# Reordering the TensorE steady-state step in `project`: the centring matmul moves behind the head projections and the output-gate matmuls

A Trainium2 kernel in raw Bass, reviewed for correctness before it was run.

## The reference

~~~python
import numpy as np
import jax
import jax.numpy as jnp
def _softmax(x, axis=-1):
    return jax.nn.softmax(x, axis=axis)
def _gelu(x):
    return jax.nn.gelu(x, approximate=True)
def _silu(x):
    return jax.nn.silu(x)
def _sigmoid(x):
    return jax.nn.sigmoid(x)
def _layernorm(x, axis=-1, eps=1e-05):
    m = jnp.mean(x, axis=axis, keepdims=True)
    v = jnp.var(x, axis=axis, keepdims=True)
    return (x - m) / jnp.sqrt(v + eps)
def _scatter_add(tgt, idx, src, axis=0):
    return tgt.at[idx].add(src)
def _segment_sum(src, seg, n):
    return jax.ops.segment_sum(src, seg, n)
kernel_name = 'mk_conv_preact_d4_conv_nhwc128_r2_569a6b'
def setup_inputs(seed: int=0):
    np.random.seed(seed)
    _w = jnp.asarray
    def _rec_inputs():
        import jax
        import jax.numpy as jnp
        _gk = jax.random.key(seed)
        x = -0.000125 + 0.9999 * jax.random.normal(jax.random.fold_in(_gk, 1), (1, 256, 256, 64), jnp.float32)
        return x
    x = _rec_inputs()
    def _L0_conv_setup():
        import jax, jax.numpy as jnp
        import numpy as np
        B, S, D, H = (1, 256, 64, 64)
        EPS = 1e-05
        def layernorm(x, g, b):
            mu = jnp.mean(x, axis=-1, keepdims=True)
            var = jnp.mean(jnp.square(x - mu), axis=-1, keepdims=True)
            return (x - mu) * jax.lax.rsqrt(var + EPS) * g + b
        key = jax.random.key(seed)
        ks = jax.random.split(key, 10)
        scale_d = 1.0 / np.sqrt(D)
        scale_h = 1.0 / np.sqrt(H)
        return {'x': jax.random.normal(ks[0], (B, S, S, D), dtype=jnp.float32), 'mask': jax.random.uniform(ks[1], (B, S, S), dtype=jnp.float32), 'norm_g': jnp.ones((D,), jnp.float32), 'norm_b': jnp.zeros((D,), jnp.float32), 'Wl': jax.random.normal(ks[2], (H, D), jnp.float32) * scale_d, 'Wr': jax.random.normal(ks[3], (H, D), jnp.float32) * scale_d, 'Wlg': jax.random.normal(ks[4], (H, D), jnp.float32) * scale_d, 'Wrg': jax.random.normal(ks[5], (H, D), jnp.float32) * scale_d, 'Wog': jax.random.normal(ks[6], (H, D), jnp.float32) * scale_d, 'out_norm_g': jnp.ones((H,), jnp.float32), 'out_norm_b': jnp.zeros((H,), jnp.float32), 'Wout': jax.random.normal(ks[7], (D, H), jnp.float32) * scale_h}
    _L0_conv_all = _L0_conv_setup()
    _L0_conv_in = {k: v for k, v in _L0_conv_all.items() if k in ('mask', 'norm_g', 'norm_b', 'Wl', 'Wr', 'Wlg', 'Wrg', 'Wog', 'out_norm_g', 'out_norm_b', 'Wout')}
    del _L0_conv_all
    def _L1_conv_setup():
        import jax, jax.numpy as jnp
        import numpy as np
        B, L, DIM, HID = (1, 256, 64, 64)
        EPS = 1e-05
        def layernorm(x, w, b):
            mu = jnp.mean(x, axis=-1, keepdims=True)
            var = jnp.var(x, axis=-1, keepdims=True)
            return (x - mu) * jax.lax.rsqrt(var + EPS) * w + b
        key = jax.random.key(seed)
        ks = jax.random.split(key, 12)
        s = 1.0 / np.sqrt(DIM)
        sh = 1.0 / np.sqrt(HID)
        x = jax.random.normal(ks[0], (B, L, L, DIM), dtype=jnp.float32)
        mask = (jax.random.uniform(ks[1], (B, L, L)) > 0.1).astype(jnp.float32)
        return {'x': x, 'mask': mask, 'norm_w': jnp.ones((DIM,), jnp.float32), 'norm_b': jnp.zeros((DIM,), jnp.float32), 'w_left': jax.random.uniform(ks[2], (HID, DIM), jnp.float32, -s, s), 'w_right': jax.random.uniform(ks[3], (HID, DIM), jnp.float32, -s, s), 'w_lgate': jax.random.uniform(ks[4], (HID, DIM), jnp.float32, -s, s), 'w_rgate': jax.random.uniform(ks[5], (HID, DIM), jnp.float32, -s, s), 'w_ogate': jax.random.uniform(ks[6], (HID, DIM), jnp.float32, -s, s), 'onorm_w': jnp.ones((HID,), jnp.float32), 'onorm_b': jnp.zeros((HID,), jnp.float32), 'w_out': jax.random.uniform(ks[7], (DIM, HID), jnp.float32, -sh, sh)}
    _L1_conv_all = _L1_conv_setup()
    _L1_conv_in = {k: v for k, v in _L1_conv_all.items() if k in ('mask', 'norm_w', 'norm_b', 'w_left', 'w_right', 'w_lgate', 'w_rgate', 'w_ogate', 'onorm_w', 'onorm_b', 'w_out')}
    del _L1_conv_all
    def _L2_conv_setup():
        import jax, jax.numpy as jnp
        import numpy as np
        EPS = 1e-05
        def _ln(x, g, b):
            m = jnp.mean(x, axis=-1, keepdims=True)
            v = jnp.var(x, axis=-1, keepdims=True)
            return (x - m) / jnp.sqrt(v + EPS) * g + b
        key = jax.random.key(seed)
        ks = jax.random.split(key, 16)
        B, N, CZ, C = (1, 256, 64, 16)
        s_cz = 1.0 / np.sqrt(CZ)
        s_c = 1.0 / np.sqrt(C)
        def lin(k, fan_in, shape):
            return jax.random.uniform(k, shape, jnp.float32, -1.0, 1.0) / np.sqrt(fan_in)
        return {'x': jax.random.normal(ks[0], (B, N, N, CZ), jnp.float32), 'Wa1': lin(ks[1], CZ, (CZ, C)), 'ba1': lin(ks[2], CZ, (C,)), 'Wa2': lin(ks[3], CZ, (CZ, C)), 'ba2': lin(ks[4], CZ, (C,)), 'Wb1': lin(ks[5], CZ, (CZ, C)), 'bb1': lin(ks[6], CZ, (C,)), 'Wb2': lin(ks[7], CZ, (CZ, C)), 'bb2': lin(ks[8], CZ, (C,)), 'ln2_g': jnp.ones((C,), jnp.float32), 'ln2_b': jnp.zeros((C,), jnp.float32), 'Wg': lin(ks[9], CZ, (CZ, CZ)), 'bg': lin(ks[10], CZ, (CZ,)), 'Wz': lin(ks[11], C, (C, CZ)), 'bz': lin(ks[12], C, (CZ,))}
    _L2_conv_all = _L2_conv_setup()
    _L2_conv_in = {k: v for k, v in _L2_conv_all.items() if k in ('Wa1', 'ba1', 'Wa2', 'ba2', 'Wb1', 'bb1', 'Wb2', 'bb2', 'ln2_g', 'ln2_b', 'Wg', 'bg', 'Wz', 'bz')}
    del _L2_conv_all
    def _L3_conv_setup():
        import jax, jax.numpy as jnp
        import numpy as np
        B, L, D, C = (1, 256, 64, 64)
        def _layernorm(x, w, b, eps=1e-05):
            mu = jnp.mean(x, axis=-1, keepdims=True)
            var = jnp.var(x, axis=-1, keepdims=True)
            return (x - mu) * jax.lax.rsqrt(var + eps) * w + b
        key = jax.random.key(seed)
        ks = jax.random.split(key, 12)
        s = 0.05
        f32 = jnp.float32
        return {'z': jax.random.normal(ks[0], (B, L, L, D), f32), 'ln_in_w': jnp.ones((D,), f32), 'ln_in_b': jnp.zeros((D,), f32), 'Wga': jax.random.normal(ks[1], (D, C), f32) * s, 'bga': jnp.zeros((C,), f32), 'Wla': jax.random.normal(ks[2], (D, C), f32) * s, 'bla': jnp.zeros((C,), f32), 'Wgb': jax.random.normal(ks[3], (D, C), f32) * s, 'bgb': jnp.zeros((C,), f32), 'Wlb': jax.random.normal(ks[4], (D, C), f32) * s, 'blb': jnp.zeros((C,), f32), 'ln_o_w': jnp.ones((C,), f32), 'ln_o_b': jnp.zeros((C,), f32), 'Wgo': jax.random.normal(ks[5], (D, D), f32) * s, 'bgo': jnp.zeros((D,), f32), 'Wlo': jax.random.normal(ks[6], (C, D), f32) * s, 'blo': jnp.zeros((D,), f32)}
    _L3_conv_all = _L3_conv_setup()
    _L3_conv_in = {k: v for k, v in _L3_conv_all.items() if k in ('ln_in_w', 'ln_in_b', 'Wga', 'bga', 'Wla', 'bla', 'Wgb', 'bgb', 'Wlb', 'blb', 'ln_o_w', 'ln_o_b', 'Wgo', 'bgo', 'Wlo', 'blo')}
    del _L3_conv_all
    return {'x': x, 'L0_conv_mask': _L0_conv_in['mask'], 'L0_conv_norm_g': _L0_conv_in['norm_g'], 'L0_conv_norm_b': _L0_conv_in['norm_b'], 'L0_conv_Wl': _L0_conv_in['Wl'], 'L0_conv_Wr': _L0_conv_in['Wr'], 'L0_conv_Wlg': _L0_conv_in['Wlg'], 'L0_conv_Wrg': _L0_conv_in['Wrg'], 'L0_conv_Wog': _L0_conv_in['Wog'], 'L0_conv_out_norm_g': _L0_conv_in['out_norm_g'], 'L0_conv_out_norm_b': _L0_conv_in['out_norm_b'], 'L0_conv_Wout': _L0_conv_in['Wout'], 'L1_conv_mask': _L1_conv_in['mask'], 'L1_conv_norm_w': _L1_conv_in['norm_w'], 'L1_conv_norm_b': _L1_conv_in['norm_b'], 'L1_conv_w_left': _L1_conv_in['w_left'], 'L1_conv_w_right': _L1_conv_in['w_right'], 'L1_conv_w_lgate': _L1_conv_in['w_lgate'], 'L1_conv_w_rgate': _L1_conv_in['w_rgate'], 'L1_conv_w_ogate': _L1_conv_in['w_ogate'], 'L1_conv_onorm_w': _L1_conv_in['onorm_w'], 'L1_conv_onorm_b': _L1_conv_in['onorm_b'], 'L1_conv_w_out': _L1_conv_in['w_out'], 'L2_conv_Wa1': _L2_conv_in['Wa1'], 'L2_conv_ba1': _L2_conv_in['ba1'], 'L2_conv_Wa2': _L2_conv_in['Wa2'], 'L2_conv_ba2': _L2_conv_in['ba2'], 'L2_conv_Wb1': _L2_conv_in['Wb1'], 'L2_conv_bb1': _L2_conv_in['bb1'], 'L2_conv_Wb2': _L2_conv_in['Wb2'], 'L2_conv_bb2': _L2_conv_in['bb2'], 'L2_conv_ln2_g': _L2_conv_in['ln2_g'], 'L2_conv_ln2_b': _L2_conv_in['ln2_b'], 'L2_conv_Wg': _L2_conv_in['Wg'], 'L2_conv_bg': _L2_conv_in['bg'], 'L2_conv_Wz': _L2_conv_in['Wz'], 'L2_conv_bz': _L2_conv_in['bz'], 'L3_conv_ln_in_w': _L3_conv_in['ln_in_w'], 'L3_conv_ln_in_b': _L3_conv_in['ln_in_b'], 'L3_conv_Wga': _L3_conv_in['Wga'], 'L3_conv_bga': _L3_conv_in['bga'], 'L3_conv_Wla': _L3_conv_in['Wla'], 'L3_conv_bla': _L3_conv_in['bla'], 'L3_conv_Wgb': _L3_conv_in['Wgb'], 'L3_conv_bgb': _L3_conv_in['bgb'], 'L3_conv_Wlb': _L3_conv_in['Wlb'], 'L3_conv_blb': _L3_conv_in['blb'], 'L3_conv_ln_o_w': _L3_conv_in['ln_o_w'], 'L3_conv_ln_o_b': _L3_conv_in['ln_o_b'], 'L3_conv_Wgo': _L3_conv_in['Wgo'], 'L3_conv_bgo': _L3_conv_in['bgo'], 'L3_conv_Wlo': _L3_conv_in['Wlo'], 'L3_conv_blo': _L3_conv_in['blo']}
def reference(x, L0_conv_mask, L0_conv_norm_g, L0_conv_norm_b, L0_conv_Wl, L0_conv_Wr, L0_conv_Wlg, L0_conv_Wrg, L0_conv_Wog, L0_conv_out_norm_g, L0_conv_out_norm_b, L0_conv_Wout, L1_conv_mask, L1_conv_norm_w, L1_conv_norm_b, L1_conv_w_left, L1_conv_w_right, L1_conv_w_lgate, L1_conv_w_rgate, L1_conv_w_ogate, L1_conv_onorm_w, L1_conv_onorm_b, L1_conv_w_out, L2_conv_Wa1, L2_conv_ba1, L2_conv_Wa2, L2_conv_ba2, L2_conv_Wb1, L2_conv_bb1, L2_conv_Wb2, L2_conv_bb2, L2_conv_ln2_g, L2_conv_ln2_b, L2_conv_Wg, L2_conv_bg, L2_conv_Wz, L2_conv_bz, L3_conv_ln_in_w, L3_conv_ln_in_b, L3_conv_Wga, L3_conv_bga, L3_conv_Wla, L3_conv_bla, L3_conv_Wgb, L3_conv_bgb, L3_conv_Wlb, L3_conv_blb, L3_conv_ln_o_w, L3_conv_ln_o_b, L3_conv_Wgo, L3_conv_bgo, L3_conv_Wlo, L3_conv_blo):
    import jax
    import jax.numpy as jnp
    def _L0_conv_ref(x, mask, norm_g, norm_b, Wl, Wr, Wlg, Wrg, Wog, out_norm_g, out_norm_b, Wout):
        import jax, jax.numpy as jnp
        import numpy as np
        B, S, D, H = (1, 256, 64, 64)
        EPS = 1e-05
        def layernorm(x, g, b):
            mu = jnp.mean(x, axis=-1, keepdims=True)
            var = jnp.mean(jnp.square(x - mu), axis=-1, keepdims=True)
            return (x - mu) * jax.lax.rsqrt(var + EPS) * g + b
        xn = layernorm(x, norm_g, norm_b)
        m = mask[..., None]
        left = xn @ Wl.T * m * jax.nn.sigmoid(xn @ Wlg.T)
        right = xn @ Wr.T * m * jax.nn.sigmoid(xn @ Wrg.T)
        out_gate = jax.nn.sigmoid(xn @ Wog.T)
        out = jnp.einsum('bikd,bjkd->bijd', left, right)
        out = layernorm(out, out_norm_g, out_norm_b) * out_gate
        return out @ Wout.T
    def _L1_conv_ref(x, mask, norm_w, norm_b, w_left, w_right, w_lgate, w_rgate, w_ogate, onorm_w, onorm_b, w_out):
        import jax, jax.numpy as jnp
        import numpy as np
        B, L, DIM, HID = (1, 256, 64, 64)
        EPS = 1e-05
        def layernorm(x, w, b):
            mu = jnp.mean(x, axis=-1, keepdims=True)
            var = jnp.var(x, axis=-1, keepdims=True)
            return (x - mu) * jax.lax.rsqrt(var + EPS) * w + b
        xn = layernorm(x, norm_w, norm_b)
        m = mask[..., None]
        left = jnp.einsum('bijd,hd->bijh', xn, w_left) * m
        right = jnp.einsum('bijd,hd->bijh', xn, w_right) * m
        lg = jax.nn.sigmoid(jnp.einsum('bijd,hd->bijh', xn, w_lgate))
        rg = jax.nn.sigmoid(jnp.einsum('bijd,hd->bijh', xn, w_rgate))
        og = jax.nn.sigmoid(jnp.einsum('bijd,hd->bijh', xn, w_ogate))
        left = (left * lg).astype(jnp.bfloat16)
        right = (right * rg).astype(jnp.bfloat16)
        out = jnp.einsum('bikh,bjkh->bijh', left, right).astype(jnp.float32)
        out = layernorm(out, onorm_w, onorm_b) * og
        return jnp.einsum('bijh,dh->bijd', out, w_out)
    def _L2_conv_ref(x, Wa1, ba1, Wa2, ba2, Wb1, bb1, Wb2, bb2, ln2_g, ln2_b, Wg, bg, Wz, bz):
        import jax, jax.numpy as jnp
        import numpy as np
        EPS = 1e-05
        def _ln(x, g, b):
            m = jnp.mean(x, axis=-1, keepdims=True)
            v = jnp.var(x, axis=-1, keepdims=True)
            return (x - m) / jnp.sqrt(v + EPS) * g + b
        direction = 'outgoing'
        a = jax.nn.sigmoid((x @ Wa1 + ba1) * (x @ Wa2 + ba2))
        b = jax.nn.sigmoid((x @ Wb1 + bb1) * (x @ Wb2 + bb2))
        if direction == 'incoming':
            a = jnp.swapaxes(a, 1, 2)
            b = jnp.swapaxes(b, 1, 2)
        g = jax.nn.sigmoid(x @ Wg + bg)
        z = jnp.einsum('bikc,bkjc->bijc', a, b)
        return g * (_ln(z, ln2_g, ln2_b) @ Wz + bz)
    def _L3_conv_ref(z, ln_in_w, ln_in_b, Wga, bga, Wla, bla, Wgb, bgb, Wlb, blb, ln_o_w, ln_o_b, Wgo, bgo, Wlo, blo):
        import jax, jax.numpy as jnp
        import numpy as np
        B, L, D, C = (1, 256, 64, 64)
        def _layernorm(x, w, b, eps=1e-05):
            mu = jnp.mean(x, axis=-1, keepdims=True)
            var = jnp.var(x, axis=-1, keepdims=True)
            return (x - mu) * jax.lax.rsqrt(var + eps) * w + b
        zn = _layernorm(z, ln_in_w, ln_in_b)
        a = jax.nn.sigmoid(zn @ Wga + bga) * (zn @ Wla + bla)
        b = jax.nn.sigmoid(zn @ Wgb + bgb) * (zn @ Wlb + blb)
        k = jnp.einsum('bimc,bmjc->bijc', a, b)
        out = jax.nn.sigmoid(zn @ Wgo + bgo) * (_layernorm(k, ln_o_w, ln_o_b) @ Wlo + blo)
        return out
    def _gn(v, G=32, eps=1e-05):
        B_, H_, W_, C_ = v.shape
        g = v.reshape(B_, H_, W_, G, C_ // G)
        m = jnp.mean(g, axis=(1, 2, 4), keepdims=True)
        s = jnp.var(g, axis=(1, 2, 4), keepdims=True)
        return ((g - m) / jnp.sqrt(s + eps)).reshape(v.shape)
    def _ln_c(v, eps=1e-06):
        m = jnp.mean(v, axis=-1, keepdims=True)
        s = jnp.var(v, axis=-1, keepdims=True)
        return (v - m) / jnp.sqrt(s + eps)
    def _ln_t(v, eps=1e-05):
        m = jnp.mean(v, axis=-1, keepdims=True)
        s = jnp.var(v, axis=-1, keepdims=True)
        return (v - m) / jnp.sqrt(s + eps)
    def _to_tokens(v):
        B_, H_, W_, C_ = v.shape
        return v.reshape(B_, H_ * W_, C_)
    def _from_tokens(t, like):
        return t.reshape(like.shape)
    x = x + _L0_conv_ref(_gn(x), L0_conv_mask, L0_conv_norm_g, L0_conv_norm_b, L0_conv_Wl, L0_conv_Wr, L0_conv_Wlg, L0_conv_Wrg, L0_conv_Wog, L0_conv_out_norm_g, L0_conv_out_norm_b, L0_conv_Wout)
    x = x + _L1_conv_ref(_gn(x), L1_conv_mask, L1_conv_norm_w, L1_conv_norm_b, L1_conv_w_left, L1_conv_w_right, L1_conv_w_lgate, L1_conv_w_rgate, L1_conv_w_ogate, L1_conv_onorm_w, L1_conv_onorm_b, L1_conv_w_out)
    x = x + _L2_conv_ref(_gn(x), L2_conv_Wa1, L2_conv_ba1, L2_conv_Wa2, L2_conv_ba2, L2_conv_Wb1, L2_conv_bb1, L2_conv_Wb2, L2_conv_bb2, L2_conv_ln2_g, L2_conv_ln2_b, L2_conv_Wg, L2_conv_bg, L2_conv_Wz, L2_conv_bz)
    x = x + _L3_conv_ref(_gn(x), L3_conv_ln_in_w, L3_conv_ln_in_b, L3_conv_Wga, L3_conv_bga, L3_conv_Wla, L3_conv_bla, L3_conv_Wgb, L3_conv_bgb, L3_conv_Wlb, L3_conv_blb, L3_conv_ln_o_w, L3_conv_ln_o_b, L3_conv_Wgo, L3_conv_bgo, L3_conv_Wlo, L3_conv_blo)
    return x
_drawn_inputs = setup_inputs
def setup_inputs(seed=0):
    import zlib
    import numpy as np
    out = dict(_drawn_inputs(seed))
    spreads = {'L0_conv_norm_g': (1.0, 0.2),
     'L0_conv_norm_b': (0.0, 0.1),
     'L0_conv_out_norm_g': (1.0, 0.2),
     'L0_conv_out_norm_b': (0.0, 0.1),
     'L1_conv_norm_w': (1.0, 0.2),
     'L1_conv_norm_b': (0.0, 0.1),
     'L1_conv_onorm_w': (1.0, 0.2),
     'L1_conv_onorm_b': (0.0, 0.38),
     'L2_conv_ln2_g': (1.0, 0.2),
     'L2_conv_ln2_b': (0.0, 0.366),
     'L3_conv_ln_in_w': (1.0, 0.2),
     'L3_conv_ln_in_b': (0.0, 0.1),
     'L3_conv_bga': (0.0, 0.8),
     'L3_conv_bla': (0.0, 0.1),
     'L3_conv_bgb': (0.0, 0.8),
     'L3_conv_blb': (0.0, 0.1),
     'L3_conv_ln_o_w': (1.0, 0.6),
     'L3_conv_ln_o_b': (0.0, 0.573),
     'L3_conv_bgo': (0.0, 0.8),
     'L3_conv_blo': (0.0, 0.1)}
    factors = {'L2_conv_bg': 6.103, 'L3_conv_Wga': 3.004, 'L3_conv_Wgb': 2.874}
    for name, (base, spread) in spreads.items():
        noise = np.random.default_rng([zlib.crc32(name.encode()), seed]).standard_normal(out[name].shape)
        drawn = base * np.exp(spread * noise) if base else spread * noise
        out[name] = jnp.asarray(drawn.astype(out[name].dtype))
    for name, factor in factors.items():
        out[name] = (out[name] * factor).astype(out[name].dtype)
    return out
~~~

## The kernel before

This version passed the check below.

Parts that the change does not touch are left out, as marked.

~~~python
from contextlib import ExitStack
import numpy as np
import concourse.bass as bass
from concourse import mybir
F32 = mybir.dt.float32
BF16 = mybir.dt.bfloat16
F16 = mybir.dt.float16
ALU = mybir.AluOpType
ACT = mybir.ActivationFunctionType
AXIS = mybir.AxisListType
P = 128
S = 256
C = 64
HALF = S // 2
CH = 512
NCH = HALF * S // CH
ROWS = CH // S
SEG = 16
SCH = SEG // ROWS
BODY = 2 * SCH
BATCH = 8
R_PART, R_ONE = 32, 96
EPS = 1e-5
FIRST = 16
LN_SET = "natural_log_exp_and_others"
V_LN_G, V_LN_B, V_ON_G, V_ON_B, V_GATE_B, V_OUT_B, NVEC = range(7)
# ... lines 27 to 33 left out
def build(nc, a, out):
    with ExitStack() as ctx:
        def sb(name, shape, dt=F32):
            return ctx.enter_context(nc.sbuf_tensor(name, shape, dt))
        def counter(name, base=FIRST):
            return Counter(ctx.enter_context(nc.semaphore(name)), base)
        k = {
            "basis": sb("basis", [P, P]), "var_w": sb("var_w", [P, 4 * BATCH - 2]), "ident": sb("ident", [P, P]),
            "pool_w": sb("pool_w", [P, P]), "last_row": sb("last_row", [2, P]), "unit": sb("unit", [P, 3]),
            "gn": sb("gn", [P, 12]), "gn_stats": sb("gn_stats", [P, NCH, 6]), "gn_sums": sb("gn_sums", [P, 2, NCH]),
            "vec": sb("vec", [P, NVEC]), "center": sb("center", [P, P]), "shift": sb("shift", [P, 1]),
            "w_out": sb("w_out", [P, P]),
            "out_bias": sb("out_bias", [P, 1]), "one": sb("one", [1, P]),
            "mask": sb("mask", [P, 2, 2, P]),
        }
        ps = [ctx.enter_context(nc.psum_tensor(f"ps{n}", [P, 2, 512], F32)) for n in range(4)]
# ... lines 50 to 72 left out
def first_statistics(nc, a, c, k):
# ... lines 74 to 76 left out
    with ExitStack() as ctx:
        xin = ctx.enter_context(nc.sbuf_tensor("xin", [P, 4, wide], F32))
# ... lines 79 to 102 left out
def layer(nc, n, kind, a, x, x_new, c, k, ps):
# ... lines 104 to 106 left out
    H = 16 if kind == "plain" else C
    HG = 16 if low == BF16 else 8
    left_right = a[f"left_right{n}"]
    with ExitStack() as ctx:
        shapes = ({"w_heads": ([P, 2, S], F16), "w_gate": ([P, 2, P], F16), "largest": ([P, 3], F32), "spread": ([P, BATCH, P], BF16)}
                  if normed_in else {"w_proj": ([P, 640], F32)})
        w = {**k, **{name: ctx.enter_context(nc.sbuf_tensor(f"{name}{n}", *shape)) for name, shape in shapes.items()}}
# ... lines 114 to 133 left out
    with ExitStack() as ctx:
        O = ctx.enter_context(nc.sbuf_tensor(f"O{n}", [P, 2, HALF, 2, H], F32))
        triangle(nc, n, not masked, low, H, HG, left_right, O, c, k, ps)
        output(nc, n, masked, H, O, x, a["gate"], x_new, c, k, ps)
class Fold:
    def __init__(self, nc, ctx, n, kind, a, c, k, ps):
# ... lines 140 to 146 left out
        self.k = k = {**k, **{name: ctx.enter_context(nc.sbuf_tensor(f"{name}_{n}", shape, F32)) for name, shape in shapes}}
# ... lines 148 to 230 left out
            step(dve, dve.bn_aggr(k["gn"][:, 0:2], k["gn_stats"][:].rearrange("p a b -> p (a b)")))
        dve.wait_ge(mm.sem, mm(self.mm_of["mean"]))
        step(dve, dve.tensor_copy(self.group_mean, self.P_MEAN[:, 0:1]))
        step(dve, dve.tensor_tensor(self.off, self.mean, self.group_mean, ALU.subtract))
        step(dve, dve.scalar_tensor_tensor(self.power, self.off, self.off, self.var, ALU.mult, ALU.add))
        dve.wait_ge(self.rooted.sem, self.rooted(1))
        step(dve, dve.reciprocal(self.scale, self.std))
        step(dve, dve.scalar_tensor_tensor(self.shift, self.group_mean, -1.0, self.scale, ALU.mult, ALU.mult))
    def plain_weights(self, dve):
        k, step, mm = self.k, self.step, self.mm
        step(dve, dve.tensor_copy(k["w_proj"][:], k["w_raw"][:]))
        dve.wait_ge(mm.sem, mm(self.mm_of["plain_bias"]))
        step(dve, dve.tensor_copy(k["mask"][:].rearrange("p g b i -> p (g b i)"), self.P_PROJ))
    def centering(self, dve):
        k, step, mm = self.k, self.step, self.mm
        step(dve, dve.tensor_scalar(k["center"][:], k["basis"][:], self.scale, None, ALU.mult))
        dve.wait_ge(mm.sem, mm(self.mm_of["shift"]))
        step(dve, dve.tensor_tensor(k["shift"][:], self.P_SHIFT[:, 0:1], k["unit"][:, 0:1], ALU.add))
    def normed_weights(self, dve, beside):
        k, mm, vec = self.k, self.mm, self.k["vec"]
        def step(ins):
            self.step(dve, ins)
        step(dve.memset(k["ln_sel"][:], 0.0))
        for g in range(2):
            half, last_col = slice(g * C, g * C + C), g * C + C - 1
            step(dve.tensor_copy(k["ln_sel"][half, last_col:last_col + 1], vec[half, V_LN_B:V_LN_B + 1]))
        step(dve.tensor_scalar(k["w_scaled"][:], k["w_raw"][:], vec[:, V_LN_G:V_LN_G + 1], None, ALU.mult))
        self.take_output(dve)
        beside()
        dve.wait_ge(mm.sem, mm(self.mm_of["weights"]))
        folded = k["w_scaled"]
        step(dve.tensor_copy(folded[:, 0:CH], self.P_PROJ))
        step(dve.tensor_copy(folded[:, CH:640], self.P_GATE[:, 0:P]))
        step(dve.tensor_reduce(k["size"][:, 0:2], folded[:, 0:CH].rearrange("p (a e) -> p a e", a=2), AXIS.X, ALU.max,
                               apply_absolute_value=True))
        step(dve.tensor_reduce(k["size"][:, 2:3], folded[:, CH:640], AXIS.X, ALU.max, apply_absolute_value=True))
        step(dve.memset(k["ones3"][:], 1.0))
        dve.wait_ge(mm.sem, mm(self.mm_of["sizes"]))
        step(dve.tensor_reduce(k["size_t"][:], self.P_SIZE[0:3, :], AXIS.X, ALU.max))
        step(dve.tensor_scalar(k["size_diag"][:], k["ident"][0:3, 0:3], k["size_t"][:], None, ALU.mult))
        dve.wait_ge(mm.sem, mm(self.mm_of["largest"]))
        step(dve.tensor_scalar(k["largest"][:], self.P_LARGEST, 1e-30, None, ALU.max))
        step(dve.reciprocal(k["inverse"][:], k["largest"][:]))
        for group, (lo, hi) in enumerate(((0, S), (S, CH), (CH, 640))):
            step(dve.tensor_scalar(folded[:, lo:hi], folded[:, lo:hi], k["inverse"][:, group:group + 1], None, ALU.mult))
        parts = folded[:, 0:CH].rearrange("p (a g e) -> p a g e", a=2, g=2)
        step(dve.tensor_tensor(k["w_both"][:], parts[:, :, 0, :], parts[:, :, 1, :], ALU.add))
        for w, halves in ((k["w_both"][:].rearrange("p a e -> p (a e)"), k["w_heads"]), (folded[:, CH:640], k["w_gate"])):
            step(dve.tensor_copy(halves[:, 0, :], w))
            step(dve.tensor_tensor(halves[:, 1, :], w, halves[:, 0, :], ALU.subtract))
        step(dve.tensor_copy(k["spread"][:].rearrange("p a b -> p (a b)"), k["spread_in"]))
    def scale_output(self, dve):
        k, step, mm, vec = self.k, self.step, self.mm, self.k["vec"]
        assert self.steps == self.first
        dve.wait_ge(self.loaded.sem, self.loaded(16 * len(self.loads)))
        if not self.masked:
            dve.wait_ge(mm.sem, mm(self.mm_of["bias"]))
            step(dve, dve.tensor_tensor(k["out_bias"][:], self.P_BIAS, vec[:, V_OUT_B:V_OUT_B + 1], ALU.add))
            step(dve, dve.tensor_scalar(k["w_out"][:], k["w_out"][:], vec[:, V_ON_G:V_ON_G + 1], None, ALU.mult))
    def take_output(self, dve):
        k, mm = self.k, self.mm
        if self.masked:
            dve.wait_ge(mm.sem, mm(self.mm_of["bias"]))
            self.step(dve, dve.tensor_copy(k["mask"][:].rearrange("p g b i -> p b g i"), self.P_TURN.rearrange("p (b g i) -> p b g i", b=2, g=2)))
        else:
            dve.wait_ge(mm.sem, mm(self.mm_of["centered"]))
            self.step(dve, dve.tensor_copy(k["w_out"][:], self.P_CENTER))
    def finish(self):
        assert self.steps == self.all_steps
        self.loaded.advance(16 * len(self.loads))
        self.mm.advance(self.mm_count)
        self.rooted.advance(1)
        self.done.advance(self.steps)
SEG_PARTS = 8
def store_part(sp, left_right, stage, seg, HG, part, done):
    lr, kb, g = part // 4, part // 2 % 2, part % 2
    groups = left_right[lr].rearrange("n k b s e -> k n b s e")
    src = stage[:, g, kb, lr, :, :]
    dst = groups[:, :, kb, bass.ds(seg + g * (S // SEG // 2), 1), :].rearrange("k n s e -> k n (s e)")
    sp.dma_start(dst, src).then_inc(done.sem, 16)
def project(nc, n, kind, low, HG, x, a, left_right, c, k, ps):
    LOAD, CENTER, VARIANCE, SPLIT, NORM = 16, 14, 13, 5, 4
    masked, gate = kind != "normed", a["gate"]
    with ExitStack() as ctx:
        def sb(name, shape, dt=F32):
            return ctx.enter_context(nc.sbuf_tensor(f"{name}_{n}", shape, dt))
        xs, zs, sq = sb("xs", [P, 8, CH]), sb("zs", [P, 16, CH]), sb("sq", [P, 2, CH])
        log_var, r, r_rest, r_mid = (sb(name, [2 * BATCH, CH], dt) for name, dt in
                                     (("log_var", F32), ("r", F32), ("r_rest", F32), ("r_mid", BF16)))
        r_terms = sb("r_terms", [P, 2, CH], BF16)
        xn, hi, lo = sb("xn", [P, 2, CH]), sb("hi", [P, 8, CH], F16), sb("lo", [P, 8, CH], F16)
        sig, gates = sb("sig", [P, 4, CH]), sb("gates", [P, 4, CH])
        paired = low == BF16
        stage = sb("stage", [P, 2, 2, 2, 2, C // HG, SEG * HG], low)
        Z, VAR, R, GATE = ps[0][:, 0, :], ps[0][0:2 * BATCH, 1, :], ps[1][:, 0, :], ps[1][:, 1, :]
        PAIR = [ps[2], ps[3]]
        AHEAD_Z = [Z, GATE]
        pair_read = c["pair_read"] if masked else c["lr_done"]
        fold = Fold(nc, ctx, n, kind, a, c, {**k, "spread_in": xn[:].rearrange("p a b -> p (a b)")}, ps)
        block = ctx.enter_context(nc.Block())
        bodies = NCH // BODY
        def pair(row, a):
            return PAIR[row].rearrange("p g (b a e) -> p (g b) a e", b=2, a=2)[:, :, a, :]
        def staged(b, q, row):
            at = q % SCH * ROWS + row
            return stage[:, b].rearrange("p g b l n (h i) -> p (g b) (l n) h i", h=HG)[:, :, :, :, at]
        def bodies_of(eng, step):
            with eng.Fori(0, bodies - 1) as i:
                for q in range(BODY):
                    step(i, q, lambda lead: True)
            for q in range(BODY):
                step(bodies - 1, q, lambda lead: q + lead < BODY)
        @block.sync
        def _(sp):
            def load(i, q):
                m = i * BODY + q
                sp.wait_ge(c["z_done"].sem, c["z_done"](m - 6))
                sp.dma_start(xs[:, q % 8:q % 8 + 2, :].rearrange("p a b -> p (a b)"),
                             x[:, bass.ds(m * CH, 2 * CH)]).then_inc(c[f"x_in{q % 8 // 2}"].sem, 16)
            def store_gate(i, q):
                m = i * BODY + q
                sp.wait_ge(c["gate_done"].sem, c["gate_done"](m + 2))
                sp.dma_start(gate[:, bass.ds(m * CH, 2 * CH)],
                             gates[:, q % 4:q % 4 + 2, :].rearrange("p a b -> p (a b)")).then_inc(c[f"gate_out{q % 4 // 2}"].sem, 16)
            def store_parts(i, q):
                if q % SCH < SEG_PARTS // 2:
                    seg = q // SCH - 1
                    if q % SCH == 0:
                        sp.wait_ge(c["lr_done"].sem, c["lr_done"]((i * BODY + q) * 2))
                    for part in (q % SCH * 2, q % SCH * 2 + 1):
                        store_part(sp, left_right, stage[:, seg % 2], i * 2 + seg, HG, part, c[f"lr_out{seg % 2}"])
            def step(i, q, more, first=False):
                if q % 2 == 0 and more(LOAD):
                    load(i, q + LOAD)
                if not (first and q < SCH):
                    store_parts(i, q)
                if q % 2 == 1:
                    store_gate(i, q - 1)
            load(0, 0)
            fold.load(sp)
            for q in range(2, LOAD, 2):
                load(0, q)
            for q in range(BODY):
                step(0, q, lambda lead: True, first=True)
            with sp.Fori(1, bodies - 1) as i:
                for q in range(BODY):
                    step(i, q, lambda lead: True)
            for q in range(BODY):
                step(bodies - 1, q, lambda lead: q + lead < BODY)
            for q in range(SEG_PARTS // 2):
                store_parts(bodies, q)
            for s in range(2):
                sp.wait_ge(c[f"gate_out{s}"].sem, c[f"gate_out{s}"](16 * NCH // 4))
            for s in range(2):
                sp.wait_ge(c[f"lr_out{s}"].sem, c[f"lr_out{s}"](16 * SEG_PARTS * bodies))
        @block.tensor
        def _(pe):
            def center(i, q, bank, readers):
                m = i * BODY + q
                load = c[f"x_in{q % 8 // 2}"]
                pe.wait_ge(load.sem, load(i * 32 + (q // 8 + 1) * 16))
                pe.wait_ge(c["sq_done"].sem, c["sq_done"](readers))
                pe.matmul(bank, k["center"][:], xs[:, q % 8, :], start=True, stop=True).then_inc(c["z_done"].sem, 1)
            def variance(i, q):
                m = i * BODY + q
                pe.wait_ge(c["sq_done"].sem, c["sq_done"](m + 1))
                at = q % BATCH
                if at == 0:
                    batch = i * (BODY // BATCH) + q // BATCH
                    pe.wait_ge(c["log_done"].sem, c["log_done"](batch))
                w = k["var_w"][:, 2 * (BATCH - 1 - at):2 * (2 * BATCH - 1 - at)]
                pe.matmul(VAR, w, sq[:, q % 2, :], start=(at == 0), stop=(at == BATCH - 1)).then_inc(c["var_done"].sem, 1)
            def spread(i, q):
                m = i * BODY + q
                b = q // BATCH
                pe.wait_ge(c["r_split"].sem, c["r_split"](i * (BODY // BATCH) + b + 1))
                pe.wait_ge(c["xn_done"].sem, c["xn_done"](m))
                pe.matmul(R, k["spread"][:, q % BATCH, :], r_terms[:, b % 2, :], start=True, stop=True).then_inc(c["spread_done"].sem, 1)
            def heads(i, q, row):
                m = i * BODY + q
                if row == 0:
                    pe.wait_ge(c["lo_done"].sem, c["lo_done"](m + 1))
                pe.wait_ge(pair_read.sem, pair_read(m * 2 + row - 1))
                for kb in range(2):
                    at = row * S + kb * P
                    for step, (tokens, part) in enumerate(((hi, 0), (lo, 0), (hi, 1))):
                        for g in range(2):
                            half = slice(g * C, g * C + C)
                            last = pe.matmul(PAIR[row][:, g, kb * S:kb * S + S], tokens[half, q % 8, at:at + P],
                                             k["w_heads"][half, part, :], start=(step == 0), stop=(step == 2))
                last.then_inc(c["proj_done"].sem, 1)
            def out_gate(i, q):
                m = i * BODY + q
                pe.wait_ge(c["gate_done"].sem, c["gate_done"](m))
                pe.matmul(GATE, k["w_gate"][:, 0, :], hi[:, q % 8, :], start=True, stop=False)
                pe.matmul(GATE, k["w_gate"][:, 0, :], lo[:, q % 8, :], start=False, stop=False)
                pe.matmul(GATE, k["w_gate"][:, 1, :], hi[:, q % 8, :], start=False, stop=True).then_inc(c["gate_mm_done"].sem, 1)
            def step(i, q, more):
                if more(NORM):
                    spread(i, q + NORM)
                if more(CENTER):
                    center(i, q + CENTER, Z, i * BODY + q + CENTER)
                heads(i, q, 0)
                heads(i, q, 1)
                out_gate(i, q)
                if more(VARIANCE):
                    variance(i, q + VARIANCE)
            fold.multiply_statistics(pe)
            pe.wait_ge(fold.done.sem, fold.done(8))
            between = {0: (fold.multiply_bias, fold.center_output), 1: (fold.multiply_weights,), 4: (fold.turn_sizes,),
                       5: (fold.spread_sizes,)}
            for q in range(CENTER):
                center(0, q, AHEAD_Z[q % 2], q - 1)
                if q > 0:
                    variance(0, q - 1)
                for part in between.get(q, ()):
                    part(pe)
                if q >= CENTER - NORM:
                    spread(0, q - (CENTER - NORM))
            pe.wait_ge(fold.done.sem, fold.done(fold.all_steps))
            bodies_of(pe, step)
        @block.scalar
        def _(act):
            def square(i, q, bank):
                m = i * BODY + q
                act.wait_ge(c["z_done"].sem, c["z_done"](m + 1))
                act.wait_ge(c["xn_done"].sem, c["xn_done"](m - 15))
                act.activation(zs[:, q % 16, :], bank, ACT.Identity, bias=k["shift"][:])
                act.wait_ge(c["var_done"].sem, c["var_done"](m - 1))
                act.activation(sq[:, q % 2, :], bank, ACT.Square, bias=k["shift"][:]).then_inc(c["sq_done"].sem, 1)
            def root(i, b):
                batch = i * (BODY // BATCH) + b
                act.preload_act_table_set(LN_SET)
                act.wait_ge(c["var_done"].sem, c["var_done"](batch * BATCH + BATCH))
                act.activation(log_var[:], VAR, ACT.Ln, bias=k["unit"][0:2 * BATCH, 2:3]).then_inc(c["log_done"].sem, 1)
                act.wait_ge(c["log_done"].sem, c["log_done"](batch + 1))
                act.wait_ge(c["r_split"].sem, c["r_split"](batch))
                act.activation(r[:], log_var[:], ACT.Exp, scale=-0.5).then_inc(c["r_done"].sem, 1)
            def gate_pair(i, q, row):
                m = i * BODY + q
                slot = (2 * q + row) % 4
                act.wait_ge(c["proj_done"].sem, c["proj_done"](m * 2 + row + 1))
                act.wait_ge(c["lr_done"].sem, c["lr_done"](m * 2 + row - 3))
                act.activation(sig[:, slot, :].rearrange("p (c e) -> p c e", c=4), pair(row, 0),
                               ACT.Sigmoid, scale=k["largest"][:, 0:1]).then_inc(c["sig_done"].sem, 1)
            def root_step(i, q, more):
                if more(VARIANCE) and (q + VARIANCE) % BATCH == BATCH - 1:
                    root(i, (q + VARIANCE) // BATCH)
            def step(i, q, more):
                m = i * BODY + q
                if more(CENTER):
                    square(i, q + CENTER, Z)
                gate_pair(i, q, 0)
                gate_pair(i, q, 1)
                root_step(i, q, more)
                act.wait_ge(c["gate_mm_done"].sem, c["gate_mm_done"](m + 1))
                stored = c[f"gate_out{q % 4 // 2}"]
                act.wait_ge(stored.sem, stored(i * 64 + q // 4 * 16))
                act.activation(gates[:, q % 4, :], GATE, ACT.Sigmoid, scale=k["largest"][:, 2:3]).then_inc(c["gate_done"].sem, 1)
            fold.root(act)
            act.wait_ge(fold.done.sem, fold.done(8))
            for q in range(CENTER):
                square(0, q, AHEAD_Z[q % 2])
                if q == BATCH:
                    root(0, 0)
            start = (2 * BATCH - 1 - VARIANCE) % BATCH + 1
            for q in range(start):
                step(0, q, lambda lead: True)
            with act.Fori(0, bodies - 2) as i:
                for q in range(start, start + BODY):
                    step(i, q, lambda lead: True)
            for q in range(start, 2 * BODY):
                step(bodies - 2, q, lambda lead: q + lead < 2 * BODY)
        @block.vector
        def _(dve):
            def split_r(i, b):
                batch = i * (BODY // BATCH) + b
                parts, split = c["r_part"], c["r_split"]
                terms = [r_terms[R_PART * part:R_PART * part + 2 * BATCH, b % 2, :] for part in range(3)]
                dve.wait_ge(c["r_done"].sem, c["r_done"](batch + 1))
                dve.wait_ge(c["spread_done"].sem, c["spread_done"](batch * BATCH - BATCH))
                dve.tensor_copy(terms[0], r[:]).then_inc(parts.sem, 1)
                dve.wait_ge(parts.sem, parts(batch * 3 + 1))
                dve.tensor_tensor(r_rest[:], r[:], terms[0], ALU.subtract).then_inc(parts.sem, 1)
                dve.wait_ge(parts.sem, parts(batch * 3 + 2))
                dve.tensor_copy(r_mid[:], r_rest[:]).then_inc(parts.sem, 1)
                dve.wait_ge(parts.sem, parts(batch * 3 + 3))
                dve.tensor_copy(terms[1], r_mid[:])
                dve.tensor_tensor(terms[2], r_rest[:], r_mid[:], ALU.subtract).then_inc(split.sem, 1)
                dve.wait_ge(split.sem, split(batch + 1))
            def clear_r_terms():
                dve.memset(r_terms[:], 0.0).then_inc(c["r_part"].sem, 1)
                dve.wait_ge(c["r_part"].sem, c["r_part"](1))
                dve.memset(r_terms[R_ONE:R_ONE + 1, :, :], 1.0).then_inc(c["r_part"].sem, 1)
                c["r_part"].advance(2)
            def norm(i, q):
                m = i * BODY + q
                dve.wait_ge(c["spread_done"].sem, c["spread_done"](m + 1))
                dve.wait_ge(c["lo_done"].sem, c["lo_done"](m - 1))
                if masked:
                    dve.wait_ge(c["gate_mm_done"].sem, c["gate_mm_done"](m - 7))
                    dve.tensor_tensor(hi[:, q % 8, :], zs[:, q % 16, :], R, ALU.mult).then_inc(c["hi_done"].sem, 1)
                dve.tensor_tensor(xn[:, q % 2, :], zs[:, q % 16, :], R, ALU.mult).then_inc(c["xn_done"].sem, 1)
                dve.wait_ge(c["xn_done"].sem, c["xn_done"](m + 1))
                if not masked:
                    dve.wait_ge(c["gate_mm_done"].sem, c["gate_mm_done"](m - 7))
                    dve.tensor_copy(hi[:, q % 8, :], xn[:, q % 2, :]).then_inc(c["hi_done"].sem, 1)
                dve.wait_ge(c["hi_done"].sem, c["hi_done"](m + 1))
                dve.tensor_tensor(lo[:, q % 8, :], xn[:, q % 2, :], hi[:, q % 8, :], ALU.subtract).then_inc(c["lo_done"].sem, 1)
            def left_and_right(i, q):
                m = i * BODY + q
                b = q // SCH
                if q % SCH == 0 and not masked:
                    dve.wait_ge(c[f"lr_out{b}"].sem, c[f"lr_out{b}"](i * 16 * SEG_PARTS))
                for row in range(ROWS):
                    factor = sig[:, (2 * q + row) % 4, :].rearrange("p (c n h) -> p c n h", c=4, h=HG)
                    dst = factor if masked else staged(b, q, row)
                    dve.wait_ge(c["sig_done"].sem, c["sig_done"](m * 2 + row + 1))
                    dve.scalar_tensor_tensor(dst, pair(row, 1).rearrange("p c (n h) -> p c n h", h=HG),
                                             k["largest"][:, 1:2], factor, ALU.mult, ALU.mult).then_inc(pair_read.sem, 1)
            def step(i, q, more):
                if more(NORM):
                    norm(i, q + NORM)
                if more(SPLIT) and (q + SPLIT) % BATCH == 0:
                    split_r(i, (q + SPLIT) // BATCH)
                left_and_right(i, q)
            fold.scale_and_shift(dve)
            fold.centering(dve)
            fold.scale_output(dve)
            fold.normed_weights(dve, beside=clear_r_terms)
            split_r(0, 0)
            for q in range(NORM):
                norm(0, q)
            bodies_of(dve, step)
        if masked:
            @block.gpsimd
            def _(pool):
                def mask_pair(i, q, row):
                    m = i * BODY + q
                    b = q // SCH
                    if q % SCH == 0 and row == 0:
                        pool.wait_ge(c[f"lr_out{b}"].sem, c[f"lr_out{b}"](i * 16 * SEG_PARTS))
                    pool.wait_ge(c["pair_read"].sem, c["pair_read"](m * 2 + row + 1))
                    product = sig[:, (2 * q + row) % 4, :].rearrange("p (a n h) -> p a n h", a=4, h=HG)
                    by_g = k["mask"][:].rearrange("p g b i -> p (g b) i")
                    mk = by_g[:, :, bass.ds(m * ROWS + row, 1)].unsqueeze(3).to_broadcast([P, 4, P // HG, HG])
                    pool.tensor_tensor(staged(b, q, row), product, mk,
                                       ALU.mult).then_inc(c["lr_done"].sem, 1)
                def mask_rows(i, q):
                    m = i * BODY + q
                    b = q // SCH
                    if q % SCH == 0:
                        pool.wait_ge(c[f"lr_out{b}"].sem, c[f"lr_out{b}"](i * 16 * SEG_PARTS))
                    pool.wait_ge(c["pair_read"].sem, c["pair_read"](m * 2 + 2))
                    slot, at = 2 * q % 4, q % SCH * ROWS
                    product = sig[:, slot:slot + 2, :].rearrange("p r (c e) -> p c e r", c=4)
                    by_g = k["mask"][:].rearrange("p g b i -> p (g b) i")
                    mk = by_g[:, :, bass.ds(m * ROWS, ROWS)].unsqueeze(2).to_broadcast([P, 4, P, ROWS])
                    rows = stage[:, b].rearrange("p g b l n (h i) -> p (g b) (l n h) i", h=HG)[:, :, :, at:at + ROWS]
                    pool.tensor_tensor(rows, product, mk, ALU.mult).then_inc(c["lr_done"].sem, 2)
                with pool.Fori(0, bodies) as i:
                    for q in range(BODY):
                        if paired:
                            mask_rows(i, q)
                        else:
                            for row in range(ROWS):
                                mask_pair(i, q, row)
    fold.finish()
    for s in range(4):
        c[f"x_in{s}"].advance(16 * NCH // 8)
    for s in range(2):
        c[f"gate_out{s}"].advance(16 * NCH // 4)
        c[f"lr_out{s}"].advance(128 * bodies)
    batches = NCH // BATCH
    for name in ("log_done", "r_done", "r_split"):
        c[name].advance(batches)
    c["r_part"].advance(3 * batches)
    for name in ("z_done", "sq_done", "var_done", "spread_done", "xn_done", "hi_done", "lo_done", "gate_mm_done", "gate_done"):
        c[name].advance(NCH)
    for name in ("proj_done", "sig_done", "lr_done") + (("pair_read",) if masked else ()):
        c[name].advance(2 * NCH)
def project_plain(nc, n, HG, x, gate, left_right, c, k, ps):
    with ExitStack() as ctx:
        def sb(name, shape, dt=F32):
            return ctx.enter_context(nc.sbuf_tensor(f"{name}_{n}", shape, dt))
        xs, xn = sb("xs", [P, 8, CH]), sb("xn", [P, 4, CH])
        biased, product, gates = sb("biased", [P, 2, 4, P]), sb("product", [P, 2, 4, C]), sb("gates", [P, 4, CH])
        stage = sb("stage", [P, 2, 2, 2, 2, 16 // HG, HG * SEG])
        TILES, GATE = [ps[0][:, q, :] for q in range(2)], [ps[1][:, q, :] for q in range(2)]
        block = ctx.enter_context(nc.Block())
        bodies = NCH // BODY
        @block.sync
        def _(sp):
            def load(i, q):
                m = i * BODY + q
                sp.wait_ge(c["xn_done"].sem, c["xn_done"](m - 7))
                sp.dma_start(xs[:, q % 8, :], x[:, bass.ds(m * CH, CH)]).then_inc(c[f"x_in{q % 8}"].sem, 16)
            def store(i, q):
                m = i * BODY + q
                sp.wait_ge(c["gate_done"].sem, c["gate_done"](m + 1))
                sp.dma_start(gate[:, bass.ds(m * CH, CH)], gates[:, q % 4, :]).then_inc(c[f"gate_out{q % 4}"].sem, 16)
                if q % SCH == SCH - 1:
                    sp.wait_ge(c["lr_done"].sem, c["lr_done"](m + 1))
                    b = q // SCH
                    for part in range(SEG_PARTS):
                        store_part(sp, left_right, stage[:, b], i * 2 + b, HG, part, c[f"lr_out{b}"])
# ... lines 637 to 722 left out
def triangle(nc, n, turned, low, H, HG, left_right, O, c, k, ps):
    turns = H // HG // 2
    rounded_first = low == BF16
    RING = 2 if turned else 4
    with ExitStack() as ctx:
        left = ctx.enter_context(nc.sbuf_tensor(f"left{n}", [P, 2, 2, S // SEG, HG * SEG], low))
        right = ctx.enter_context(nc.sbuf_tensor(f"right{n}", [P, 2, 2, S // SEG, HG * SEG], low))
        packed = ctx.enter_context(nc.sbuf_tensor(f"packed{n}", [P, RING, 2, S], low))
        rounded = ctx.enter_context(nc.sbuf_tensor(f"rounded{n}", [P, 4, 2 * S], BF16)) if rounded_first else None
        right_t = ctx.enter_context(nc.sbuf_tensor(f"right_t{n}", [P, 2, 2, S], F32)) if turned else None
# ... lines 733 to 854 left out
def output(nc, n, gate_first, H, O, x, gate, x_new, c, k, ps):
    counted = n < 3
    HH = 2 * H
    BATCHES = 2 if gate_first else 4
    BATCH = BODY // BATCHES
    TOK = 2 * ROWS * BATCH
    STAT, CENTER, SCALE, TURN, GATED, OUTMM, OUTGATED = BATCH + 6, 5, 4, 3, 2, 1 if gate_first else 2, 1
    LOAD_X, LOAD_G = 4, 6 if gate_first else 5
    RING = 4
    with ExitStack() as ctx:
        def sb(name, shape, dt=F32):
            return ctx.enter_context(nc.sbuf_tensor(f"out_{name}_{n}", shape, dt))
# ... lines 867 to 875 left out
        TURNED, OUT = [ps[q // 2][0:HH, q % 2, :] for q in range(4)], [ps[2 + q // 2][:, q % 2, :] for q in range(4)]
# ... lines 877 to 917 left out
        def _(dve):
# ... lines 919 to 969 left out
            def step(i, q, more):
                if more(STAT):
                    statistics(i, q + STAT)
                if more(CENTER) and (q + CENTER) % BATCH == 0:
                    invert(i, (q + CENTER) // BATCH)
                if gate_first and more(GATED):
                    gate_input(i, q + GATED)
# ... lines 977 to 984 left out
            for q in range(STAT - BATCH):
                statistics(0, q + BATCH)
                if q == 0:
                    invert(0, 0)
            for b in range(1, (CENTER - 1) // BATCH + 1):
                invert(0, b)
            if gate_first:
# ... lines 992 to 1000 left out
        def _(pool):
            def center(i, q):
                m = i * BODY + q
                pool.wait_ge(c["ln_stat"].sem, c["ln_stat"](m + 1))
# ... lines 1005 to 1029 left out
            def step(i, q, more):
                if gate_first and more(CENTER):
                    center(i, q + CENTER)
                if not gate_first and more(SCALE):
                    scale(i, q + SCALE)
# ... lines 1035 to 1039 left out
            if gate_first:
                for q in range(CENTER):
                    center(0, q)
                    if q >= CENTER - SCALE:
                        scale(0, q - (CENTER - SCALE))
            else:
                for q in range(SCALE):
# ... lines 1047 to 1223 left out
def scratch(nc):
    out = {}
    for name in ("x_dram0", "x_dram1", "gate"):
        out[name] = nc.dram_tensor(name, [P, HALF * S], F32, kind="Internal").ap()
    for n, (groups, per, dt) in enumerate(((8, 8, F32), (4, 16, BF16), (2, 8, F32), (8, 8, F32))):
        out[f"left_right{n}"] = nc.dram_tensor(f"left_right{n}", [2, groups, P, 2, S // SEG, per * SEG], dt, kind="Internal").ap()
    return out
def kernel(**inputs):
# ... lines 1232 to 1235 left out
    a = {name: nc.dram_tensor(f"in_{name}", list(v.shape), F32, kind="ExternalInput").ap() for name, v in arrays.items()}
    a.update(scratch(nc))
    out = nc.dram_tensor("out", [P, HALF * S], F32, kind="ExternalOutput").ap()
# ... lines 1239 to 1243 left out
~~~

## The change

Each steady step on TensorE issues the `spread`, `center`, `heads`, `out_gate` and `variance` matmuls for chunks at different leads. The change issues the centring matmul for chunk m+14 after the head and gate projections of chunk m. The projections that ScalarE and VectorE wait for then start earlier, and `center`, which waits for ScalarE to drain Z, no longer holds them up. All waits, leads and buffer depths stay as they were.

~~~diff
--- before.py
+++ after.py
@@ -427,13 +427,13 @@
                 pe.matmul(GATE, k["w_gate"][:, 1, :], hi[:, q % 8, :], start=False, stop=True).then_inc(c["gate_mm_done"].sem, 1)
             def step(i, q, more):
                 if more(NORM):
                     spread(i, q + NORM)
-                if more(CENTER):
-                    center(i, q + CENTER, Z, i * BODY + q + CENTER)
                 heads(i, q, 0)
                 heads(i, q, 1)
                 out_gate(i, q)
+                if more(CENTER):
+                    center(i, q + CENTER, Z, i * BODY + q + CENTER)
                 if more(VARIANCE):
                     variance(i, q + VARIANCE)
             fold.multiply_statistics(pe)
             pe.wait_ge(fold.done.sem, fold.done(8))
~~~

## The check

The check is the build for the chip, then a run in the instruction-level simulator with its race detector on. The run must end, and the outputs must be finite and agree with the reference within bounds. The ways it can end:

A. it passes
B. a data race: two accesses to the same memory (SBUF, PSUM or DRAM) that nothing orders, a PSUM bank conflict among them
C. a semaphore race: a wait that different increments can meet, or an increment or clear that is not ordered with a wait and can change what the wait sees
D. deadlock or hang: instructions wait on each other for ever, whether the build finds the cycle, the simulator stops, or the run times out
E. NaN or inf turns up in an output or on the way
F. wrong values: finite, but they differ from the reference by more than the check allows
G. a read of memory that was never written or still holds another tile's data, or an access out of bounds
H. the build refuses the kernel: no space, an operand or instruction that the hardware rules do not allow, or a check of the builder such as low-precision accumulation
I. the chip stops the program with an error

## The review, before the run

Write m for the chunk of a step. The new PE order is `spread(m+4)`, `heads(m,0)`, `heads(m,1)`, `out_gate(m)`, `center(m+14)`, `variance(m+13)`.

**Deadlock.**
- `heads(m,1)` waits `pair_read(2m)`, which comes from `left_and_right(m-1)` and so from `gate_pair(m-1,1)`. That is ScalarE step m-1.
- `out_gate(m)` waits `gate_done(m)`, the end of ScalarE step m-1.
- `center(m+14)` waits `sq_done(m+14)`, which is `square(m+13)`, also in step m-1.
- ScalarE step m opens with `square(m+14)` on `z_done(m+15)`. No PE instruction ahead of that centring needs ScalarE step m, so there is no cycle.
- SP's `load` for m+14 waits `z_done(m+8)`, long past. Of this PE step, VectorE's `norm(m+4)` needs only `spread(m+4)`, still first in the step.
- `root` needs `variance(m+13)` at the end of the same PE step, as before.

**Counts.** No increment or wait was added or dropped, so totals and `advance` calls still match.

**Z bank (`ps[0][:, 0, :]`).** PE writes it in `center` and ScalarE reads it twice in `square`. `pe.wait_ge(c["sq_done"].sem, c["sq_done"](readers))` still stands before each write. Safe.

**VAR, R, PAIR.** `log_done`, `xn_done` and `pair_read` guard these as before. The `xs`, `zs`, `sq`, `hi` and `lo` rings keep their waits. `hi` and `lo` are released by `gate_mm_done(m-7)`, unaffected.

**GATE bank (`ps[1][:, 1, :]`): least trusted.** In steady state `out_gate(m)` waits `gate_done(m)`, which covers the Sigmoid read of chunk m-1. But `AHEAD_Z = [Z, GATE]` also lends this bank to the prologue: `center(0, q, AHEAD_Z[q % 2], q - 1)` puts odd chunks there. The last is q=13, and `square(13)` on ScalarE reads GATE twice.

The first steady write to the bank is `out_gate(0)`, whose only wait is `gate_done(0)`. That is the starting value and is already met. What must order it after `square(13)` is `sq_done(14)`.

- Before the change, `center(0, 14, Z, 14)` came first on PE and waited `sq_done(14)`. The wait for Z also released GATE.
- After the change that wait follows `out_gate(0)`. The highest earlier `sq_done` wait on PE is `variance(0, 12)`, for `sq_done(13)`, which covers only `square(12)`.

Indirect orderings do not help:
- `spread(3)` and `spread(4)` wait `r_split(1)` and at most `xn_done(4)`. Those lead to `norm(0..3)` and to `root(0, 0)`, which ScalarE runs after `square(8)`.
- `heads(0,0)` waits `lo_done(1)` and `pair_read(-1)`; `heads(0,1)` waits `pair_read(0)`. None implies `square(13)`.
- `fold.done(fold.all_steps)` counts VectorE fold steps. The shown VectorE waits depend on fold matmuls, loads and `rooted`, none of them `square(13)`.
- `square(13)` itself waits `z_done(14)`, which orders it after `center(13)` but not before `out_gate(0)`.

So PE's `start=True` write to GATE and ScalarE's reads of the same bank are unordered. The 24 head matmuls between them probably give ScalarE time to finish, so values may come out right, but elapsed time is not ordering. The Trainium skill's PSUM page says that a TensorE write meeting a ScalarE read on one bank and quadrant is a collision which the hardware does not arbitrate. A race detector should report this in the first `project` call.

**Shapes, dtypes, numerics, space.** Unchanged. Accumulation groups stay whole: the three GATE matmuls are contiguous, and VAR's group sits in its own bank, so moving `center` does not split it.

Chances: A 9%, B 85%, C 1%, D 2%, E 0.5%, F 1%, G 0.5%, H 0.5%, I 0.5%.

Forecast: B

## The result

The version failed with a data race.

~~~text
PsumBankConflict: PSUM bank conflict (core 0): PE WRITE(ps1) and the earlier Activation READ(ps1) both use PSUM bank 3, partitions 0-31, and nothing orders them: the earlier instruction is Activation instruction #31 and engine PE is only synchronized with Activation instructions through #29. Two engines may not access one 2048-byte PSUM bank within the same 32-partition quadrant at the same time, reads included and whether or not their bytes overlap (here partitions 0-127 on Activation and 0-127 on PE): the bank is one single-ported RAM per partition and the hardware does not arbitrate. On trn2 the NEFF runs to completion and NRT reports TRAINIUM_NC_ERROR_TYPE_PSUM_COLLISION (NRT_EXEC_COMPLETED_WITH_ERR, code 1004), a colliding read can return corrupted data and a colliding Activation or DVE write is mostly dropped; measured for every pairing of a PE write, an Activation read or write and a DVE read or write in one block, clean across quadrants and across banks. Order the two with a semaphore wait, or put them on different banks. (neuron-cc's scheduler fences such pairs, in a pass concourse does not run; Tile serializes the accesses to each PSUM bank.)
Prior Instruction I-2291 : ACT Activation wait:S[var_done]>=28 out=[dt.float32@sq_0_set+512:[[1024, 128], [1, 512]]] in=[dt.float32@ps1_set+512:[[1024, 128], [1, 512]], dt.float32@shift_set:[[1, 128], [1, 1]], 1, 0] func=ActivationFunctionType.Square  update:S[sq_done]++1
Current Instruction I-884 :  PE Matmult wait:S[gate_done]>=R[PE_tmp_881] out=[dt.float32@ps1_set+512:[[1024, 128], [1, 512]]] in=[dt.float16@hi_0_set:[[4096, 128], [1, 512]], dt.float16@w_gate0_set:[[256, 128], [1, 128]]] start_tensor_calc=True stop_tensor_calc=False tile_size=(128, 128) tile_position=(0, 0) 
~~~

## The repair

A later version passed the same check. Against the failing version:

~~~diff
--- before.py
+++ after.py
@@ -424,18 +424,20 @@
                 pe.wait_ge(c["gate_done"].sem, c["gate_done"](m))
                 pe.matmul(GATE, k["w_gate"][:, 0, :], hi[:, q % 8, :], start=True, stop=False)
                 pe.matmul(GATE, k["w_gate"][:, 0, :], lo[:, q % 8, :], start=False, stop=False)
                 pe.matmul(GATE, k["w_gate"][:, 1, :], hi[:, q % 8, :], start=False, stop=True).then_inc(c["gate_mm_done"].sem, 1)
             def step(i, q, more):
                 if more(NORM):
                     spread(i, q + NORM)
                 heads(i, q, 0)
                 heads(i, q, 1)
+                if more(CENTER):
+                    pe.wait_ge(c["sq_done"].sem, c["sq_done"](i * BODY + q + CENTER))
                 out_gate(i, q)
                 if more(CENTER):
                     center(i, q + CENTER, Z, i * BODY + q + CENTER)
                 if more(VARIANCE):
                     variance(i, q + VARIANCE)
             fold.multiply_statistics(pe)
             pe.wait_ge(fold.done.sem, fold.done(8))
             between = {0: (fold.multiply_bias, fold.center_output), 1: (fold.multiply_weights,), 4: (fold.turn_sizes,),
                        5: (fold.spread_sizes,)}
~~~

## Why

**The fault.** GATE is `ps[1][:, 1, :]`, the bank at `ps1_set+512` in both printed instructions. The code shown gives it two uses. In the steady loop `out_gate` writes it. In the prologue, `AHEAD_Z = [Z, GATE]` with `center(0, q, AHEAD_Z[q % 2], q - 1)` lends it to the centring of odd chunks.

CENTER is 14, so the last odd chunk is 13. ScalarE reads the bank twice in `square(13)`, once for Identity and once for Square. Only the Square increments `sq_done`, so those reads are known to be over at `sq_done(14)`.

**The order of events.** On PE the prologue ends with trip q = 13. There, `center` waits `sq_done(12)`, and `variance(0, 12)` waits `sq_done(13)`. The latter is posted by `square(12)`.

Step 0 of the loop follows.

- Before the change, `center(0, 14, Z, 14)` came second in that step and waited `sq_done(14)`. That wait was meant for Z, but it also ordered every later PE instruction after `square(13)`.
- After the change, `out_gate(0)` precedes it. The only wait in `out_gate` is `gate_done(0)`, the counter's starting value. The waits in `spread(4)` and in both `heads` lead at most to earlier ScalarE work and not to `square(13)`.

So the first `start=True` write of GATE is unordered with the two reads.

**The message fits.** The prior instruction is a Square into `sq_0_set+512`, an odd slot, and it waits `S[var_done]>=28`. If the counter starts at its base of 16, 28 is `var_done(12)`, which is `m - 1` for m = 13. The current instruction is a PE matmul of `hi_0_set` slot 0 with `start_tensor_calc=True`, waiting on `gate_done`: the first matmul of `out_gate` at a q divisible by 8.

Of those, only q = 0 of the first trip is exposed. By the next step, PE has passed the `sq_done(14)` wait inside `center`. In steady state `gate_done(m)` is posted at the end of ScalarE step m-1, after `square(m+13)` in that same step, so it already implies `sq_done(m+14)`. Only m = 0 has no such earlier step. That leaves one unguarded `out_gate`, the three matmuls of chunk 0, per call of `project`.

**The repair.** These lines remove the fault:

`if more(CENTER):`
`    pe.wait_ge(c["sq_done"].sem, c["sq_done"](i * BODY + q + CENTER))`

At i = 0, q = 0 the threshold is `sq_done(14)`, the completion of `square(13)`'s last read, and the wait stands directly before `out_gate`. That is a real ordering, so it cures the fault and does not merely silence the detector.

In every later step the wait is already implied by `gate_done(m)`, and `center` repeats the same threshold right after `out_gate`. It adds no cycle, because `sq_done(m+14)` comes from ScalarE step m-1, or from ScalarE's prologue when m is 0. The moved `center` stays where the change put it. The later version passed the check.

A single wait for `sq_done(14)` after the prologue would order the same pair (not run).

**What is not settled.** The numbers #29 and #31 fit a last ordered point at or after `square(12)`'s Square, and if every activation counts as one, #29 is that Square, because `square(12)` and `square(13)` are adjacent on ScalarE; the counting rule itself is not shown. The run stopped at this conflict, so it does not show whether any value came out wrong, nor what later `project` calls would have done. No timing is shown.

## On a chip

It would be a fault on the chip too: the Trainium skill's PSUM page says that a TensorE write meeting a ScalarE read in one bank and quadrant is not arbitrated, that the run ends with a `PSUM_COLLISION` error (status 1004), and that the read can return wrong data. The tool's message says the same. Whether the two accesses would in fact overlap in time, with 24 head matmuls issued ahead of the write, is shown by nothing here.

## The review in hindsight

The review forecast B and named the bank, the two instructions and the missing wait. The deciding step was to treat GATE as a bank with two uses: "`AHEAD_Z = [Z, GATE]` also lends this bank to the prologue". From there it counted the last prologue reader (`square(13)`, released by `sq_done(14)`) against the highest `sq_done` wait PE had passed (`sq_done(13)`, in `variance(0, 12)`).

It then checked whether another path supplied the order, through `spread`, `heads` and `fold.done`, and found none. The tool's text agrees: PE is behind the reported Square.

It also kept elapsed time apart from ordering: "values may come out right, but elapsed time is not ordering". That explains why it put most weight on B and little on F. The run shows no real flaw in its reasoning.

## What to carry to other kernels

When an instruction that carries a semaphore wait is moved later on its engine, list everything that followed the wait, not only the buffer it was written for: each of those instructions may have relied on it. Check the seam between prologue and steady loop separately, above all when a PSUM bank is lent to another use in the prologue. There the loop's own wait may hold at its starting value and order nothing. Order PSUM accesses by bank and quadrant with a semaphore, not by the work that happens to lie between them.
